# A change to a kernel

A Trainium2 kernel in raw Bass. Each change is traced through the code before it is run; then its result is given, and at the end why.

## The inputs

From the reference program:

~~~python
kernel_name = 'mk_gnn_resnorm_d4_gnn_r8_0df0b2'
~~~

The reference program's inputs, by name, type and shape:

~~~text
x: float32 [12500, 48]
src: int32 [400000]
dst: int32 [400000]
edge_attr_32: float32 [400000, 32]
edge_attr_40: float32 [400000, 40]
edge_weight: float32 [400000]
node_type_119: int32 [12500]
node_vec: float32 [12500]
L0_gnn_W1: float32 [128, 128]
L0_gnn_b1: float32 [128]
L0_gnn_W2: float32 [128, 48]
L0_gnn_b2: float32 [48]
L1_gnn_W: float32 [48, 48]
L1_gnn_b: float32 [48]
L2_gnn_W: float32 [48, 48]
L2_gnn_b: float32 [48]
L3_gnn_W1: float32 [48, 40]
L3_gnn_b1: float32 [48]
L3_gnn_W2: float32 [48, 48]
L3_gnn_b2: float32 [48]
L3_gnn_emb: float32 [119, 32]
L3_gnn_adaptW: float32 [32, 32]
L3_gnn_gamma: float32 [48]
L3_gnn_beta: float32 [48]
~~~

## The kernel

This version passes the check below. Parts that the changes do not touch are left out, as marked.

~~~python
import concourse.bass as bass
from concourse import mybir
from concourse.alu_op_type import AluOpType as ALU
from contextlib import ExitStack
import math
F32, BF16, F16, I32, I16 = mybir.dt.float32, mybir.dt.bfloat16, mybir.dt.float16, mybir.dt.int32, mybir.dt.int16
ACT = mybir.ActivationFunctionType
AX = mybir.AxisListType.X
ds = bass.ds
P = 128
CT = 5
NCH = 5
GT = CT * NCH
WN = 32
SPLIT = 3
WK = SPLIT * WN
WD = 6
SC = 3
ST = SC * CT
DT = GT - ST
GE = GT * P
CE = CT * P
F = 48
H0 = 128
EA, EB = 32, 40
NTYPE, G = 119, 32
BW = H0 + G
YW = F + G
F2 = 2 * F
LOW = 4096.0
BUILT = 5
MW = F + 1
CUTOFF = 6.0
LN_EPS = 1e-5
# ... lines 35 to 50 stand in the diff
        self.NT = e // P
        self.NG = e // GE
        assert self.NG * GE == e and self.NG <= P
        self.NB = -(-n // P)
        self.NP = self.NB * P
        self.NR = self.NP // WN
        assert self.NR <= ROUND_BIT
        assert sum(GROUPS) == self.NG
        self.begin = [sum(GROUPS[:q]) for q in range(PARTS)]
        self.TAIL = -(-(GROUPS[-1] * GT + self.NB) // RT)
        self.steps = GROUPS[1:] + (self.TAIL,)
        self.step0 = [sum(self.steps[:q]) for q in range(PARTS)]
        assert all(n * GT + self.NB <= k * RT for n, k in zip(GROUPS, self.steps))
        self.NS = sum(self.steps)
        self.ZT = -(-self.NS * RT // self.NG)
        self.TT = self.ZT * self.NG
        assert DT + 3 <= LINE
        assert P * self.TT < 1 << 24 and max(self.steps) <= P
        self.HB = self.NB // 2
        assert self.NB % 2 == 0 and self.HB * WD <= BANK and DT * WD <= P
        self.ND = -(-self.NP // WD)
        self.CB = max(k for k in range(1, 8) if self.NB % k == 0)
        self.NC = self.NB // self.CB
def links(eng, sem, base=0):
    count = [0]
    def link(ins):
        count[0] += 1
        ins.then_inc(sem, 1)
        eng.wait_ge(sem, base + count[0])
    return link
def bc(ap, shape):
    return ap.to_broadcast(shape)
def gnn(nc, a, out):
    pl = Plan(*a["size"])
    N, E, NT, NG, NB, NP = pl.N, pl.E, pl.NT, pl.NG, pl.NB, pl.NP
    def dram(name, shape, dt=F32):
        return nc.dram_tensor(name, shape, dt, kind="Internal").ap()
    d = dict(
# ... lines 89 to 98 left out
        htab=dram("htab", [NP, SPLIT, MW], BF16),
        gates=dram("gates", [P, NT, F]),
        hist=dram("hist", [P, PARTS, CT * NB]),
        order=dram("order", [P * pl.TT, OW]),
        blocks=dram("blocks", [pl.NS, len(RB) + 1, LINE], I32),
    )
    ctx = ExitStack()
    with ctx:
# ... lines 107 to 120 left out
            mult=sb("mult", [P, NB]),
# ... lines 122 to 125 left out
        assert 2 * NB * MW <= NP
        ps = ctx.enter_context(nc.psum_tensor("ps", [P, 8 * BANK], F32))
# ... lines 128 to 164 left out
def prologue(nc, pl, a, d, r, ps):
    NT, NG, E, NB = pl.NT, pl.NG, pl.E, pl.NB
# ... lines 167 to 171 left out
    bank = ps[:, :].rearrange("p (b c) -> p b c", c=BANK)
    with Stage(nc, "pro") as s:
# ... lines 174 to 236 left out
        def _(dve):
# ... lines 238 to 258 left out
            link(v.tensor_tensor(hi[:, :], hi[:, :], lo[:, :], ALU.subtract))
# ... lines 260 to 264 left out
            link(v.tensor_scalar(rnd[:, 1:2], rnd[:, 0:1], float(-WN), float(pl.NP), ALU.mult, ALU.add))
# ... lines 266 to 277 left out
            link(v.tensor_tensor(rowf[:, 2, :], rowf[:, 1, :], rowf[:, 0, :], ALU.subtract))
# ... lines 279 to 282 left out
            for c in range(4, NC):
                types(c)
                if c == 4:
# ... lines 286 to 288 left out
                    link(v.tensor_tensor(thi[:, :], thi[:, :], tlo[:, :], ALU.subtract))
                if c == 5:
                    link(v.tensor_reduce(tlim[:, 0:1], thi[:, :], AX, ALU.max))
                    link(v.tensor_scalar(tcount[:, 0:1], tlim[:, 0:1], float(2 ** 10 // WD + 1), None, ALU.mult))
                    link(v.tensor_copy(out1[:, DT:DT + 1], tcount[:, 0:1]))
                    link(v.tensor_scalar(out1[:, DT:DT + 1], out1[:, DT:DT + 1], 10, None, ALU.arith_shift_right))
                if c == 6:
                    link(v.tensor_copy(tcount[:, 0:1], out1[:, DT:DT + 1]))
                    link(v.tensor_scalar(tcount[:, 0:1], tcount[:, 0:1], 1.0, float(pl.ND), ALU.add, ALU.min))
                    link(v.tensor_tensor(tcount[:, 0:1], tcount[:, 0:1], rnd[:, 0:1], ALU.max))
                    link(v.tensor_scalar(tlim[:, 0:1], tcount[:, 0:1], float(-WD), float(pl.ND * WD), ALU.mult, ALU.add))
# ... lines 300 to 323 left out
        def _(act):
# ... lines 325 to 338 left out
            for c in range(NC):
                k = c % 2
                rows = slice(c * CN, (c + 1) * CN)
# ... lines 342 to 377 left out
def chunk_cols(c):
    return slice(c * CT, (c + 1) * CT)
def chunk_edges(c):
    return slice(c * CE, (c + 1) * CE)
def pass0(nc, pl, a, d, r, ps):
    NG, NB, NT = pl.NG, pl.NB, pl.NT
# ... lines 384 to 390 left out
    with Stage(nc, "l0") as s:
# ... lines 392 to 479 left out
        def _(dve):
# ... lines 481 to 492 left out
            def one_hot(g, c):
                v.tensor_tensor(lhs[0:WN, chunk_edges(c)], bc(nid[:, c:c + 1], [WN, CE]), dstb[:, ds((g % 2) * GE + c * CE, CE)], ALU.is_equal).then_inc(oht_ready, 1)
# ... lines 495 to 502 left out
            for part in range(PARTS):
              with dve.Fori(pl.begin[part], pl.begin[part] + GROUPS[part]) as g:
# ... lines 505 to 514 left out
                v.tensor_tensor(drel[:, :].rearrange("p (c t) -> p c t", t=CT), dcolf[:, :].rearrange("p (c t) -> p c t", t=CT),
                                bc(base.rearrange("p o c -> p c o"), [P, NCH, CT]), ALU.subtract).then_inc(self_rel, 1)
                v.tensor_copy(slof[:, :], slo[:, :]).then_inc(self_sd, 1)
                v.tensor_copy(shif[:, :], shi[:, :]).then_inc(self_sd, 1)
                def source_digits(c):
                    v.tensor_tensor(hlo[:, c, :, :], bc(count_row[:, None, :], [P, CT, P]),
                                    bc(slof[:, chunk_cols(c)].rearrange("p (t o) -> p t o", o=1), [P, CT, P]), ALU.is_equal)
                    v.tensor_tensor(hhi[:, c, :, :], bc(count_row[:, None, 0:NB], [P, CT, NB]),
                                    bc(shif[:, chunk_cols(c)].rearrange("p (t o) -> p t o", o=1), [P, CT, NB]), ALU.is_equal).then_inc(hs_ready, 1)
                def by_edge(steps, i):
                    dve.wait_ge(self_rel, steps)
                    dve.wait_ge(ohe_ready, i * 2 + 1)
                    v.tensor_tensor(ohe[:, :, :], bc(count_row[:, None, 0:WN], [P, GT, WN]),
                                    bc(drel[:, :].rearrange("p (t o) -> p t o", o=1), [P, GT, WN]), ALU.is_equal).then_inc(ohe_ready, 1)
                    dve.wait_ge(ohe_ready, i * 2 + 2)
                    v.tensor_copy(oheb[:, :, :, :].rearrange("p c t n -> p (c t) n"), ohe[:, :, :]).then_inc(ohe_ready, 1)
                with dve.Fori(0, rounds) as k:
# ... lines 532 to 545 left out
                    v.tensor_scalar(nid[:, :], nid[:, :], float(WN), None, ALU.add).then_inc(self_nid, 1)
# ... lines 547 to 558 left out
                with dve.Fori(0, rounds) as k:
                    w = before + k
                    v.tensor_tensor(drel[:, :], drel[:, :], bc(count_row[:, WN:WN + 1], [P, GT]), ALU.subtract).then_inc(self_rel, 1)
# ... lines 562 to 570 left out
              dve.wait_ge(hist_out, (part + 1) * 16)
              add = links(dve, self_hist, part * CT)
              v.tensor_copy(hist[:, :], hsrc).then_inc(hist_copied, 1)
              dve.wait_ge(hist_copied, part + 1)
# ... lines 575 to 578 left out
        def _(pe):
# ... lines 580 to 584 left out
            for part in range(PARTS):
              with pe.Fori(pl.begin[part], pl.begin[part] + GROUPS[part]) as g:
# ... lines 587 to 617 left out
                pe.wait_ge(hist_free, part + 1)
# ... lines 619 to 625 left out
        def _(act):
# ... lines 627 to 632 left out
            for part in range(PARTS):
              with act.Fori(pl.begin[part], pl.begin[part] + GROUPS[part]) as g:
# ... lines 635 to 643 left out
              act.wait_ge(hist_copied, part + 1)
              act.nop(nofuse=True)
              act.dma_start(d["hist"][:, part, :], hist[:, :]).then_inc(hist_out, 16)
            act.wait_ge(hist_out, (PARTS + 1) * 16)
# ... lines 648 to 653 left out
def per_block(column, count):
    return bc(column.rearrange("p (b o) -> p b o", o=1), [P, count, F])
def epilogue0(nc, pl, a, d, r, ps):
# ... lines 657 to 660 left out
    with Stage(nc, "e0") as s:
# ... lines 662 to 714 left out
        def _(pool):
# ... lines 716 to 718 left out
            def add_bias(c):
                b, k = runs[c]
                g.tensor_tensor(bias[:, c % 2, 0:k, :], bc(b2[:, None, :], [P, k, F]), per_block(r["indeg"][:, b:b + k], k), ALU.mult).then_inc(self_bias, 1)
# ... lines 722 to 730 left out
            for c in range(n + 1):
                if c < n:
                    scale_rows(c)
                if c:
# ... lines 735 to 738 left out
                    g.tensor_tensor(rest[:, (c - 1) % 2, 0:k, :], y[:, b:b + k, :], r["yhm"][:, b:b + k, 0:F], ALU.subtract).then_inc(rest_made, 1)
        @block.scalar
        def _(act):
# ... lines 742 to 744 left out
            for c in range(n + 5):
# ... lines 746 to 755 left out
                if c < n:
                    b, k = runs[c]
                    nc.scalar.activation(acc[0:F2, b * P:(b + k) * P], bc(none[0:F2, :], [F2, k * P]), ACT.Copy).then_inc(cleared, 1)
# ... lines 759 to 770 left out
        def _(dve):
# ... lines 772 to 788 left out
            link(v.tensor_tensor(rowf[:, 2, :], rowf[:, 1, :], rowf[:, 0, :], ALU.subtract))
# ... lines 790 to 803 left out
                b, k = runs[c]
                dve.wait_ge(sq_ready, c + 1)
                v.tensor_reduce(squares[:, b:b + k], sq[:, c % 2, 0:k, :], AX, ALU.add).then_inc(var_ready, 1)
            def scale(c):
                b, k = runs[c]
                xs = x[:, b:b + k, :]
                dve.wait_ge(std_ready, c + 1)
                v.reciprocal(rstd[:, b:b + k], std[:, b:b + k]).then_inc(self_v, 1)
                dve.wait_ge(self_v, c + 1)
                v.tensor_tensor(xs, xs, per_block(rstd[:, b:b + k], k), ALU.mult).then_inc(normed, 1)
            for c in range(n + 2):
                if c < n:
                    centre(c)
                if 1 <= c <= n:
                    variance(c - 1)
                if c >= 2:
                    scale(c - 2)
def load_bodies(eng, who, pl, r, g, starts=()):
    if f"{who}_bodies" not in r["regs"]:
        r["regs"][f"{who}_bodies"] = [eng.alloc_register(f"{who}_bodies{i}") for i in range(3)]
    regs = r["regs"][f"{who}_bodies"]
    eng.load(list(starts) + regs, r["meta1"][0:1, ds(g, 1), DT - len(starts):DT + 3])
    most = pl.NG * pl.ND
    if f"{who}_counts" not in r["kept"]:
        r["kept"][f"{who}_counts"] = [eng.alloc_register(f"{who}_counts{i}") for i in range(2)]
    counts = r["kept"][f"{who}_counts"]
    for count, reg in zip(counts, regs[1:]):
        eng.reg_alu(count, reg, 2 ** most.bit_length() - 1, ALU.bitwise_and)
    limits = [(1, pl.ND), (0, most), (0, most)]
    return [eng.snap(reg, min_val=lo, max_val=hi) for reg, (lo, hi) in zip([regs[0]] + counts, limits)]
def pass1(nc, pl, a, d, r, ps):
# ... lines 835 to 841 stand in the diff
    count_row = ps[:, 2 * BANK:2 * BANK + P]
    packed = ps[0:F2, 3 * BANK:3 * BANK + DT * WD]
    pair = [ps[:, (4 + 2 * k) * BANK:(6 + 2 * k) * BANK].rearrange("p (h x) -> p h x", x=BANK)[:, :, 0:HB * WD] for k in range(2)]
    turned = [ps[0:F, (6 + k) * BANK:(7 + k) * BANK] for k in range(2)]
    PB = BANK // NB
    totals = [ps[:, (4 + q // PB) * BANK + q % PB * NB:(4 + q // PB) * BANK + (q % PB + 1) * NB] for q in range(PARTS)]
    acc = r["acc"]
    LB = 4
    batches = [(b, min(LB, NB - b)) for b in range(0, NB, LB)]
    with Stage(nc, "l1") as s:
        ids = s.sb("ids", [P, 2, GT, 2], I32)
        sd = s.sb("sd", [P, 2, ST, 2], I32)
        rows = s.sb("rows", [P, 2, ST, F])
        ohe = s.sb("ohe", [P, ST, WN])
        nodes = s.sb("nodes", [P, GT])
        digits = s.sb("digits", [P, 2, GT], I32)
        far = s.sb("far", [P, ST + GT])
        near = s.sb("near", [P, DT])
        hi6 = s.sb("hi6", [P, DT])
        lo_d = s.sb("lo_d", [P, DT])
        base4 = s.sb("base4", [P, NG, SC])
        inside = s.sb("inside", [P, DT])
        key = s.sb("key", [P, 2, DT])
        iota_key = s.sb("iota_key", [P, NB * WD], F16)
        hlo = s.sb("hlo", [P, BUILT, P], BF16)
        okey = s.sb("okey", [P, BUILT, NB * WD], BF16)
        adj = s.sb("adj", [P, NB, DT * WD], F16)
        hot = s.sb("hot", [P, NCH, CT, NB], BF16)
        prod = s.sb("prod", [P, NCH, CT, NB])
        rank = s.sb("rank", [P, GT])
# ... lines 872 to 876 left out
        earlier = s.sb("earlier", [P, P], BF16)
        notearlier = s.sb("notearlier", [P, P], BF16)
        tile_p = s.sb("tile_p", [P, 1])
        tile_no = s.sb("tile_no", [P, RT])
        first_tile = s.sb("first_tile", [P, PARTS, NB])
        last_tile = s.sb("last_tile", [P, PARTS, NB])
        hist = s.sb("hist", [P, PARTS, CT * NB])
        begun = s.sb("begun", [MOST, PARTS, NB])
        block_no = s.sb("block_no", [MOST, PARTS, RT])
        blk = s.sb("blk", [MOST, PARTS, len(RB) + 1, LINE], I32)
        first_of = s.sb("first_of", [MOST, PARTS * len(RB)])
# ... lines 888 to 890 left out
        tiles = s.sb("tiles", [P, PARTS, NB], I32)
# ... lines 892 to 900 left out
        blk_ready, blk_out = s.sem("blk_ready"), s.sem("blk_out")
        first_found, blk_made = s.sem("first_found"), s.sem("blk_made")
# ... lines 903 to 906 left out
        def _(sp):
# ... lines 908 to 918 left out
            sp.wait_ge(blk_ready, RT + 1)
            for q, (step0, steps) in enumerate(zip(pl.step0, pl.steps)):
                sp.dma_start(d["blocks"][step0:step0 + steps, :, :], blk[0:steps, q, :, :]).then_inc(blk_out, 16)
            sp.wait_ge(blk_out, PARTS * 16)
# ... lines 923 to 945 left out
        def _(pool):
# ... lines 947 to 956 left out
            assert NG % 2 == 1
# ... lines 958 to 963 left out
        def _(dve):
# ... lines 965 to 978 left out
            prep(v.memset(blk[:, :, :, :], 0))
            prep(v.tensor_scalar(tile_p[:, :], r["iota_p"][:, :], float(RT), None, ALU.mult))
            prep(v.tensor_scalar(tile_no[:, :], r["iota_row"][:, 0:RT], tile_p[:, :], None, ALU.add))
            prep(v.tensor_scalar(base4[:, :, :], r["basef"][:, 0:NG, 0:SC], 4.0, None, ALU.mult))
            prep(v.tensor_scalar(r["dbase"][:, :, :], r["dbase"][:, :, :], 16.0, None, ALU.mult))
            for k in range(0, NB * WD, P):
                wide = min(P, NB * WD - k)
                prep(v.tensor_scalar(iota_key[:, k:k + wide], r["iota_row"][:, 0:wide], float(k + 1), None, ALU.add))
            done = 5 + -(-NB * WD // P)
            dve.wait_ge(totals_ready, 1)
            for q in range(PARTS):
                v.tensor_scalar(tiles[:, q, :], totals[q], float(P - 1), None, ALU.add).then_inc(self_prep, 1)
            dve.wait_ge(self_prep, done + PARTS)
            v.tensor_scalar(tiles[:, :, :], tiles[:, :, :], P.bit_length() - 1, None, ALU.arith_shift_right).then_inc(self_prep, 1)
            dve.wait_ge(self_prep, done + PARTS + 1)
            tilesf = prod[:, 0:2, :, :].rearrange("p c t b -> p (c t) b")[:, 0:PARTS, :]
            v.tensor_scalar(tilesf, tiles[:, :, :], 1.0, None, ALU.max).then_inc(self_prep, 1)
            dve.wait_ge(self_prep, done + PARTS + 2)
            for q in range(PARTS):
                v.tensor_tensor_scan(last_tile[:, q, :], ones[:, 0:NB], tilesf[:, q, :], 0.0, ALU.mult, ALU.add).then_inc(self_prep, 1)
            dve.wait_ge(self_prep, done + 2 * PARTS + 2)
            v.tensor_tensor(first_tile[:, :, :], last_tile[:, :, :], tilesf, ALU.subtract).then_inc(self_prep, 1)
            dve.wait_ge(self_prep, done + 2 * PARTS + 3)
            for q in range(PARTS):
                v.tensor_scalar(last_tile[0:1, q, :], first_tile[0:1, q, :], float(P), float(pl.step0[q] * RT * P), ALU.mult, ALU.add).then_inc(first_set, 1)
            dve.wait_ge(count_set, 1)
            dve.sem_inc(acc_added, 1)
            dve.wait_ge(none_set, 1)
            for q, (b, k) in enumerate(batches):
                if q >= 2:
                    dve.wait_ge(lone_turned, q - 1)
                v.tensor_tensor(lone[:, q % 2, 0:k, :], r["x"][:, b:b + k, :], per_block(has_none[:, b:b + k], k), ALU.mult).then_inc(lone_made, 1)
            starts = [dve.alloc_register(f"dense{t}") for t in range(DT)]
            places = [dve.alloc_register(f"place_d{t}") for t in range(DT)]
            spots = [dve.alloc_register(f"place_s{c}") for c in range(SC)]
            step, left, over = (dve.alloc_register(f"window_{k}") for k in ("step", "left", "over"))
            for reg in places + spots:
                dve.reg_mov(reg, 0)
            def add_sums(w):
                dve.wait_ge(acc_ready, w + 1)
                at = [dve.snap(reg, min_val=0, max_val=pl.NP - WN) for reg in spots] + [dve.snap(reg, min_val=0, max_val=pl.ND * WD - WD) for reg in places]
                for i in range(ADDS):
                    dve.wait_ge(acc_added, w * ADDS + i + 1)
# ... lines 1022 to 1028 stand in the diff
                v.tensor_copy(nodes[:, :], mine[:, :, 1]).then_inc(self_id, 1)
                v.tensor_scalar(digits[:, 0, :], mine[:, :, 0], P - 1, None, ALU.bitwise_and).then_inc(self_id, 1)
                v.tensor_scalar(digits[:, 1, :], mine[:, :, 0], P.bit_length() - 1, None, ALU.arith_shift_right).then_inc(self_id, 1)
                dve.wait_ge(self_id, g * 9 + 3)
                dve.sem_inc(ids_used, 1)
                v.tensor_copy(r["lof"][:, ds(g * GT, GT)], digits[:, 0, :]).then_inc(self_id, 1)
                v.tensor_copy(far[:, ST:ST + GT], digits[:, 1, :]).then_inc(self_id, 1)
                v.tensor_copy(lo_d[:, :], digits[:, 0, ST:GT]).then_inc(self_id, 1)
                v.tensor_scalar(hi6[:, :], digits[:, 1, ST:GT], float(WD), 1.0, ALU.mult, ALU.add).then_inc(self_id, 1)
# ... lines 1038 to 1044 stand in the diff
                starts32, rounds, _before, _last = load_group(dve, "dve", pl, r, g)
                bodies, before, last = load_bodies(dve, "dve", pl, r, g, starts)
                dve.reg_mov(step, 0)
                dve.reg_alu(left, rounds, WN, ALU.mult)
                dve.reg_alu(left, left, -WN, ALU.add)
                dve.wait_ge(self_id, g * 9 + 9)
                dve.nop(nofuse=True)
                with dve.Fori(0, bodies) as k:
                    w = before + k
                    dve.wait_ge(self_shift, w * 2 + 1)
                    v.scalar_tensor_tensor(inside[:, :], near[:, :], float(-16 * (WD - 1)), near[:, :], ALU.add, ALU.mult).then_inc(self_key, 1)
                    v.scalar_tensor_tensor(key[:, 0, :], near[:, :], 1.0 / 16, hi6[:, :], ALU.mult, ALU.add).then_inc(self_key, 1)
                    dve.wait_ge(self_key, w * 3 + 2)
                    v.scalar_tensor_tensor(key[:, 1, :], inside[:, :], 0.0, key[:, 0, :], ALU.is_le, ALU.mult).then_inc(self_key, 1)
                    dve.wait_ge(self_key, w * 3 + 3)
                    def one_hots(first, end):
                        for t in range(first, end):
                            dve.wait_ge(built, w * DT + t + 1)
                            v.tensor_scalar(hlo[:, t % BUILT, :], r["iota_row_bf"][:, :], lo_d[:, t:t + 1], None, ALU.is_equal)
                            v.tensor_scalar(okey[:, t % BUILT, :], iota_key[:, :], key[:, 1, t:t + 1], None, ALU.is_equal).then_inc(okey_ready, 1)
                    def blocks(c):
                        dve.wait_ge(rank_done, w * NCH + c + 1)
                        v.tensor_tensor(hot[:, c, :, :], bc(count_row[:, None, 0:NB], [P, CT, NB]),
                                        bc(far[:, ST + c * CT:ST + (c + 1) * CT].rearrange("p (t o) -> p t o", o=1), [P, CT, NB]), ALU.is_equal).then_inc(hot_ready, 1)
                    def counts(c):
                        dve.wait_ge(cum_ready, w * NCH + c + 1)
                        v.tensor_tensor(prod[:, c, :, :], cum, hot[:, c, :, :], ALU.mult).then_inc(cum_read, 1)
                    one_hots(0, 4)
                    blocks(0)
                    blocks(1)
                    one_hots(4, 7)
# ... lines 1076 to 1081 left out
                    v.tensor_tensor(ohe[:, :, :], bc(count_row[:, None, 0:4 * WN:4], [P, ST, WN]),
                                    bc(far[:, 0:ST].rearrange("p (t o) -> p t o", o=1), [P, ST, WN]), ALU.is_equal).then_inc(ohe_ready, 1)
                    counts(2)
                    for t in range(DT):
                        dve.reg_alu(places[t], starts[t], 0, ALU.add)
                        dve.reg_alu(starts[t], starts[t], WD, ALU.add)
                    for c in range(SC):
                        dve.reg_alu(spots[c], starts32[c], step, ALU.add)
                    dve.reg_alu(step, step, WN, ALU.add)
                    dve.reg_alu(over, step, -1, ALU.mult)
                    dve.reg_alu(over, over, left, ALU.add)
                    dve.reg_alu(over, over, 31, ALU.arith_shift_right)
                    dve.reg_alu(over, over, WN, ALU.bitwise_and)
                    dve.reg_alu(over, over, -1, ALU.mult)
                    dve.reg_alu(step, step, over, ALU.add)
                    blocks(4)
                    counts(3)
                    counts(4)
                    v.tensor_scalar(far[:, :], far[:, :], float(-4 * WN), None, ALU.add).then_inc(self_shift, 1)
                    v.tensor_scalar(near[:, :], near[:, :], float(-16 * WD), None, ALU.add).then_inc(self_shift, 1)
                    dve.wait_ge(cum_read, (w + 1) * NCH + 1)
                    done = v.tensor_reduce(rank[:, :], prod[:, :, :, :].rearrange("p c t b -> p (c t) b"), AX, ALU.add).then_inc(self_rank, 1)
                    dve.wait_ge(self_rank, w * 7 + 1)
                    v.tensor_copy(ranki[:, :], rank[:, :]).then_inc(self_rank, 1)
                    dve.wait_ge(self_rank, w * 7 + 2)
                    v.tensor_scalar(place[:, 0, :], ranki[:, :], P - 1, None, ALU.bitwise_and).then_inc(self_rank, 1)
                    v.tensor_scalar(place[:, 1, :], ranki[:, :], P.bit_length() - 1, None, ALU.arith_shift_right).then_inc(self_rank, 1)
                    dve.wait_ge(self_rank, w * 7 + 4)
                    v.tensor_copy(placef[:, :, :], place[:, :, :]).then_inc(self_rank, 1)
                    dve.wait_ge(self_rank, w * 7 + 5)
                    v.scalar_tensor_tensor(rowf[:, :], placef[:, 0, :], float(TT), placef[:, 1, :], ALU.mult, ALU.add).then_inc(self_rank, 1)
                    dve.wait_ge(self_rank, w * 7 + 6)
                    dve.nop(nofuse=True)
                    v.tensor_tensor(r["uidx"][:, ds(g * GT, GT)], rowf[:, :], r["uidx"][:, ds(g * GT, GT)], ALU.add).then_inc(self_rank, 1)
# ... lines 1116 to 1135 stand in the diff
        @block.tensor
        def _(pe):
            t_ = nc.tensor
            pe.sem_inc(row_free, SC)
            pe.sem_inc(group_done, 2)
            pe.sem_inc(rank_done, NCH)
            pe.sem_inc(built, BUILT)
            pe.sem_inc(packed_ready, 1)
            pe.sem_inc(acc_ready, 1)
            pe.wait_ge(ones_set, 1)
            pe.wait_ge(hist_in, 16)
            for q in range(PARTS):
                for j in range(CT):
                    done = t_.matmul(totals[q], ones[:, :], hist[:, q, j * NB:(j + 1) * NB], start=(j == 0), stop=(j == CT - 1))
            done.then_inc(totals_ready, 1)
            for q, (b, k) in enumerate(batches):
                pe.wait_ge(lone_made, q + 1)
                if q >= 2:
                    pe.wait_ge(lone_set, q - 1)
                for j in range(k):
                    done = t_.transpose(turned[q % 2][:, j * P:(j + 1) * P], lone[:, q % 2, j, :], r["ident"][:, :])
                done.then_inc(lone_turned, 1)
            pe.wait_ge(ones_set, 2)
            pe.wait_ge(lone_set, len(batches))
            pe.wait_ge(first_set, PARTS)
            def group(g, slot):
                bodies, before, _last = load_bodies(pe, "pe", pl, r, g)
                with pe.Fori(0, bodies) as k:
                    w = before + k
                    def build(first, end):
# ... lines 1166 to 1215 left out
            for part in range(PARTS):
                with pe.Fori(pl.begin[part], pl.begin[part] + 1) as g:
# ... lines 1218 to 1220 left out
                    t_.matmul(cum, ones[0:1, :], bc(last_tile[0:1, part:part + 1, :], [1, CT, NB]), start=True, stop=False, skip_group_check=True)
                    for j in range(1, CT):
                        t_.matmul(cumf[:, j * NB:CT * NB], ones[:, :], hist[:, part, 0:(CT - j) * NB], start=False, stop=False, skip_group_check=True)
                begin, slot = pl.begin[part], pl.begin[part] % 2
                with pe.Fori(0, GROUPS[part] // 2) as h:
                    group(begin + 2 * h, slot)
                    group(begin + 2 * h + 1, 1 - slot)
                if GROUPS[part] % 2:
                    with pe.Fori(begin + GROUPS[part] - 1, begin + GROUPS[part]) as g:
                        group(g, slot)
def epilogue1(nc, pl, a, d, r, ps):
# ... lines 1232 to 1235 left out
    with Stage(nc, "e1") as s:
        wt = s.sb("wt", [F2, F])
        part = s.sb("part", [F2, 1])
# ... lines 1239 to 1282 left out
        def _(pool):
            g = nc.gpsimd
            pool.wait_ge(p_high, 1)
            g.tensor_tensor(pt[:, :, :], pt[:, :, :], parts[:, :, 0, F:YW], ALU.subtract).then_inc(p_rest, 1)
            def take_high(c):
                b, k = runs[c]
                pool.wait_ge(high_made, c + 1)
                g.tensor_tensor(y[:, b:b + k, :], y[:, b:b + k, :], parts[:, b:b + k, 0, 0:F], ALU.subtract).then_inc(rest_made, 1)
            def take_mid(c):
                b, k = runs[c]
                pool.wait_ge(mid_made, c + 1)
                if c == 0:
                    pool.wait_ge(p_mid, 1)
                    g.tensor_tensor(parts[:, :, 2, F:YW], pt[:, :, :], parts[:, :, 1, F:YW], ALU.subtract).then_inc(p_rest, 1)
                    pool.wait_ge(p_rest, 2)
                g.tensor_tensor(parts[:, b:b + k, 2, 0:F], y[:, b:b + k, :], parts[:, b:b + k, 1, 0:F], ALU.subtract).then_inc(y_ready, 1)
# ... lines 1299 to 1337 left out
        def _(dve):
# ... lines 1339 to 1341 left out
            v.tensor_scalar(part[:, :], r["iota_p"][0:F2, :], float(F), None, ALU.is_lt).then_inc(w_set, 1)
            dve.wait_ge(w_set, 1)
            v.tensor_scalar(part[:, :], part[:, :], 1.0 - 1.0 / LOW, 1.0 / LOW, ALU.mult, ALU.add).then_inc(w_set, 1)
            dve.wait_ge(w_set, 2)
            dve.wait_ge(w_in, 48)
            v.tensor_scalar(wt[:, :], wt[:, :], part[:, :], None, ALU.mult).then_inc(w_set, 1)
# ... lines 1348 to 1350 left out
            def centre(c):
# ... lines 1352 to 1356 left out
                v.tensor_tensor(us, us, bc(b1[:, None, :], [P, k, F]), ALU.add).then_inc(shifted, 1)
# ... lines 1358 to 1385 left out
def load_slots(eng, who, r, blk, n, b):
    if who not in r["regs"]:
        r["regs"][who] = [eng.alloc_register(f"{who}{i}") for i in range(TEN)]
    regs = r["regs"][who]
    eng.load(regs, blk[0:1, ds(n % 2, 1), b, 0:TEN])
    return [eng.snap(reg, min_val=0, max_val=(TEN - 1) * MW) for reg in regs]
def scatter_pass(nc, pl, a, d, r, ps, layer):
    NG, NB, NT, TT = pl.NG, pl.NB, pl.NT, pl.TT
    READ0 = GROUPS[0]
# ... lines 1395 to 1397 left out
    pairs, singles, job0 = (GATES3 if gated else GATES2)
    JOBS = pairs + singles
    assert JOBS < READ0 and 2 * GATES2[0] + GATES2[1] == GATES3[2] and job0 + 2 * pairs + singles == (NG if gated else GATES3[2])
    EDGE = 32 if gated else 16
    spans = [(begin, end, many) for begin, end, many in ((0, pairs, 2), (pairs, JOBS, 1)) if end > begin]
# ... lines 1403 to 1409 left out
    LW = MW if gated else YW
    SET = NCH * LW
    look = [ps[:, c * BANK:c * BANK + CT * LW].rearrange("p (t f) -> p t f", f=LW) for c in range(NCH)]
    red = [ps[:, (NCH + k) * BANK:(NCH + k) * BANK + TEN * MW] for k in range(2)]
    count_row = ps[:, 7 * BANK:7 * BANK + P]
    first = [sum(RB[:b]) for b in range(len(RB))]
    WIDE = (NB - 1 + TEN) * MW
    STEP = len(RB)
    agg = r["agg"]
    order = d["order"].rearrange("(p t) f -> p t f", t=TT)
    LAST = len(RB) - 1
    with Stage(nc, f"l{layer}") as s:
# ... lines 1422 to 1429 left out
        ordb = [s.sb(f"ordb{b}", [P, RB[b], OW]) for b in range(len(RB))]
        assert len(set(RB)) == 1 and TEN <= LINE and STEP <= LINE
        blk = s.sb("blk", [1, 2, STEP + 1, LINE], I32)
        none = s.sb("none", [1, TEN * MW], BF16)
        ohs = [s.sb(f"ohs{b}", [P, RB[b], P]) for b in range(len(RB))]
# ... lines 1435 to 1449 left out
        ord_in = [s.sem(f"ord_in{b}") for b in range(len(RB))]
        blk_in = s.sem("blk_in")
        ohs_ready, red_ready, agg_added = s.sem("ohs_ready"), s.sem("red_ready"), s.sem("agg_added")
        if gated:
            gin = s.sb("gin", [P, 2, GT, F])
            gate = s.sb("gate", [P, GT, MW])
# ... lines 1456 to 1482 left out
        def _(sp):
            def load_order(n):
                sp.wait_ge(agg_added, n * STEP + 1)
                sp.wait_ge(blk_in, (n + 1) * 16)
                sp.nop(nofuse=True)
                sp.dma_start(blk[:, ds(n % 2, 1), :, :].rearrange("o q b k -> o (q b k)"), d["blocks"][ds(n, 1), :, :].rearrange("o b k -> o (b k)")).then_inc(blk_in, 16)
                for b in range(len(RB)):
                    sp.wait_ge(red_ready, n * len(RB) + b + 1)
                    sp.nop(nofuse=True)
                    sp.dma_start(ordb[b][:, :, :], order[:, ds(n * RT + first[b], RB[b]), :]).then_inc(ord_in[b], 16)
# ... lines 1493 to 1520 left out
            for begin, end, many in spans:
                with sp.Fori(begin, end) as g:
# ... lines 1523 to 1528 left out
            for part in range(1, PARTS):
                begin = pl.begin[part]
                with sp.Fori(begin, begin + 1) as g:
                    load_edges(g)
                    for c in range(NCH):
                        sp.wait_ge(sc[c], begin * CT * 16)
                    load_order(g - READ0)
                with sp.Fori(begin + 1, begin + GROUPS[part]) as g:
# ... lines 1537 to 1564 left out
        def _(dve):
# ... lines 1566 to 1568 left out
            dve.sem_inc(agg_added, STEP + 1)
# ... lines 1570 to 1578 left out
            for q in range(SPLIT):
                v.tensor_scalar(in_win[q * WN:(q + 1) * WN, :], r["iota_p"][q * WN:(q + 1) * WN, :], float(-q * WN), None, ALU.add)
# ... lines 1581 to 1585 left out
            def block_digits(n, b):
                lo = ordb[b][:, :, MW:OW]
                dve.wait_ge(ord_in[b], (n + 1) * 16)
                v.tensor_tensor(ohs[b][:, :, :], bc(count_row[:, None, :], [P, RB[b], P]), bc(lo, [P, RB[b], P]), ALU.is_equal).then_inc(ohs_ready, 1)
            if "first_block" not in r["regs"]:
                r["regs"]["first_block"] = [dve.alloc_register(f"first_block{b}") for b in range(STEP)]
            begins = r["regs"]["first_block"]
            def block_sums(n, b):
                if b == 0:
                    dve.wait_ge(blk_in, (n + 2) * 16)
                    dve.wait_ge(agg_zero, 2)
                    dve.load(begins, blk[0:1, ds(n % 2, 1), STEP, 0:STEP])
                dve.wait_ge(red_ready, n * STEP + b + 1 + STEP)
                dve.wait_ge(agg_added, n * STEP + b + STEP + 1)
                cols = agg[:, ds(dve.snap(begins[b], min_val=0, max_val=(NB - 1) * MW), TEN * MW)]
                v.tensor_tensor(cols, cols, red[b % 2], ALU.add).then_inc(agg_added, 1)
            def group(g, reading, late, head):
# ... lines 1603 to 1606 left out
                if gated:
                    mine = ds(g * GT, GT)
# ... lines 1609 to 1613 left out
                    v.tensor_tensor(cwa[:, :], cwg[:, :], r["adapt"][:, mine], ALU.mult).then_inc(coef_ready, 1)
                with dve.Fori(0, rounds) as k:
# ... lines 1616 to 1619 left out
                    for c in range(NCH):
                        dve.wait_ge(look_ready, m + c + 1)
                        v.tensor_tensor(oht[:, chunk_edges(c)], bc(nid[:, c:c + 1], [WK, CE]), dstb[:, ds((g % 2) * GE + c * CE, CE)], ALU.is_equal).then_inc(oht_ready, 1)
                    dve.wait_ge(oht_ready, m + NCH)
                    v.tensor_scalar(nid[:, :], nid[:, :], float(WN), None, ALU.add).then_inc(self_nid, 1)
                if gated and not reading:
                    dve.wait_ge(edge_in, (g + 1) * EDGE)
                    dve.wait_ge(coef_ready, g + 1)
                    v.tensor_tensor(gate[:, :, 0:F], gin[:, ds(g % 2, 1), :, :].rearrange("p o t f -> p (o t) f"),
                                    bc(cwg[:, :].rearrange("p (t o) -> p t o", o=1), [P, GT, F]), ALU.mult).then_inc(self_gate, 1)
                    dve.wait_ge(self_gate, g + 1)
                    v.tensor_tensor(gate[:, :, 0:F], gate[:, :, 0:F], bc(cwa[:, :].rearrange("p (t o) -> p t o", o=1), [P, GT, F]), ALU.add).then_inc(gate_ready, NCH)
                def take(c):
                    dve.wait_ge(look_ready, last * NCH + NCH + c + 1)
                    if gated:
                        dve.wait_ge(gate_ready, g * NCH + c + 1)
                        dve.wait_ge(u_ready, g * NCH + c + 1)
                        v.tensor_tensor(msg[:, chunk_cols(c), 0:MW], look[c], gate[:, chunk_cols(c), :], ALU.mult).then_inc(look_taken, 1)
# ... lines 1638 to 1645 left out
                for c in range(NCH):
                    take(c)
                    if reading and not head and c <= LAST:
                        block_digits(n, c)
                        if c == NCH - 1:
                            for b in range(NCH, len(RB)):
# ... lines 1652 to 1661 left out
                elif reading:
                    for b in range(LAST):
                        block_sums(n, b)
            with dve.Fori(0, READ0) as g:
                group(g, False, False, False)
            for part in range(1, PARTS):
                begin = pl.begin[part]
                with dve.Fori(begin, begin + 1) as g:
                    group(g, True, part > 1, True)
                with dve.Fori(begin + 1, begin + GROUPS[part]) as g:
                    group(g, True, True, False)
            with dve.Fori(NG - READ0, pl.NS) as n:
                block_digits(n, 0)
                block_sums(n - 1, LAST)
                for b in range(1, len(RB)):
                    block_digits(n, b)
                    block_sums(n, b - 1)
            block_sums(pl.NS - 1, LAST)
            if not gated:
                dve.wait_ge(logit_made, NG + 1)
        @block.tensor
        def _(pe):
            t = nc.tensor
            pe.sem_inc(look_ready, 5)
            pe.sem_inc(win_used, 2)
            pe.sem_inc(red_ready, len(RB))
            pe.sem_inc(z_ready, 2 * NCH)
            pe.wait_ge(zeros_set, 1)
            def block_reduce(n, b):
                pe.wait_ge(ohs_ready, n * len(RB) + b + 1)
                pe.wait_ge(ord_in[b], (n + 1) * 16)
                pe.wait_ge(blk_in, (n + 2) * 16)
                slots = load_slots(pe, "slot", r, blk, n, b)
                pe.wait_ge(agg_added, n * STEP + b + STEP)
                t.matmul(red[b % 2], none[:, 0:P], none[:, :], start=True, stop=False, skip_group_check=True)
                for k in range(TEN):
                    done = t.matmul(red[b % 2][:, ds(slots[k], MW)], ohs[b][:, k, :],
                                    ordb[b][:, k, 0:MW], start=False, stop=False, skip_group_check=True)
                done.then_inc(red_ready, 1)
            def make_hidden(g, many, i):
                pe.wait_ge(ea_in[i // NCH][i % NCH], (g + 1) * 16)
                pe.wait_ge(sil_ready, item0(g, many) + i + 1)
                t.matmul(zps, w1[:, :], eat[:, i // NCH, i % NCH, :], start=True, stop=True).then_inc(z_ready, 1)
            def make_gates(g, many, i):
                pe.wait_ge(sil_ready, item0(g, many) + i + 2)
                pe.wait_ge(made_copied, item0(g, many) + i + 1)
                for q in range(EV):
                    wide = F * min(2, CT - 2 * q)
                    done = t.matmul(gps[:, 2 * q * F:2 * q * F + wide], sil[:, i % 2, q * P:(q + 1) * P], w2[:, 0:wide], start=True, stop=True)
                done.then_inc(made_ready, 1)
            def jobs(g, many):
                make_hidden(g, many, 0)
                for i in range(many * NCH):
                    if i + 1 < many * NCH:
                        make_hidden(g, many, i + 1)
                    make_gates(g, many, i)
            def look_up(g):
                _starts, rounds, before, last_round = load_group(pe, "pe", pl, r, g)
                with pe.Fori(0, rounds) as k:
                    w = before + k
                    n = w * NCH
                    pe.wait_ge(win_in, (w + 1) * 16 * NCH)
                    for c in range(NCH):
                        pe.wait_ge(oht_ready, n + c + 1)
                        pe.wait_ge(look_zero, g * NCH + c + 1)
                        for j in range(CT):
                            done = t.matmul(look[c][:, j, :], oht[:, c * CE + j * P:c * CE + (j + 1) * P],
# ... lines 1729 to 1735 left out
            for begin, end, many in spans:
                with pe.Fori(begin + 1, end + 1) as g:
                    look_up(g)
                    jobs(g - 1, many)
            assert JOBS + 1 == READ0
            pe.wait_ge(made_copied, (2 * pairs + singles) * NCH + 1)
            with pe.Fori(READ0, NG) as g:
                look_up(g)
                for b in range(len(RB)):
                    block_reduce(g - READ0, b)
            with pe.Fori(NG - READ0, pl.NS) as n:
                for b in range(len(RB)):
                    block_reduce(n, b)
        @block.scalar
        def _(act):
# ... lines 1751 to 1794 left out
            def group(g, head, reading, end, many):
                _starts, _rounds, _before, last = load_group(act, "act", pl, r, g)
                def make_gates(c):
                    for t in range(c * CT, (c + 1) * CT):
                        done = nc.scalar.activation(gate[:, t, 0:F], gin[:, ds(g % 2, 1), t, :].rearrange("p o f -> p (o f)"), ACT.Identity,
                                                    bias=cwa[:, t:t + 1], scale=cwg[:, t:t + 1])
                    done.then_inc(gate_ready, 1)
                def begin(c):
                    if not head:
                        act.wait_ge(sc[c], g * (CT * 16))
                    cols = ds(g * GT + c * CT, CT)
                    if not gated:
                        act.wait_ge(look_ready, last * NCH + NCH + c + 1)
                        nc.scalar.activation(msg[:, chunk_cols(c), 0:F], look[c][:, :, 0:F], ACT.Copy)
                    nc.scalar.activation(msg[:, chunk_cols(c), MW:OW], r["lof"][:, cols].rearrange("p (t o) -> p t o", o=1), ACT.Copy)
                    nc.scalar.activation(uring[:, chunk_cols(c)], r["uidx"][:, cols], ACT.Copy).then_inc(u_ready, 1)
                def clear_look(c):
                    act.wait_ge(look_taken, g * NCH + c + 1)
                    nc.scalar.activation(look[c], bc(zero[:, :].rearrange("p (t f) -> p t f", f=1), [P, CT, LW]), ACT.Copy).then_inc(look_zero, 1)
                if gated and reading:
                    act.wait_ge(edge_in, (g + 1) * EDGE)
                    act.wait_ge(coef_ready, g + 1)
                    for c in range(NCH):
                        make_gates(c)
                begin(0)
                some_jobs(g - 1, many, 0)
                for c in range(1, NCH):
                    begin(c)
                    clear_look(c - 1)
                    some_jobs(g - 1, many, c)
                clear_look(NCH - 1)
                if gated and not end:
                    cut_weights(g + 1)
            with act.Fori(0, 1) as g:
                group(g, True, False, False, 0)
            for begin, end in ((0, WIDE // 2), (WIDE // 2, WIDE)):
                nc.scalar.activation(agg[:, begin:end], bc(zero[:, 0:1], [P, end - begin]), ACT.Copy).then_inc(agg_zero, 1)
            for begin, end, many in spans:
                with act.Fori(begin + 1, end + 1) as g:
                    group(g, False, False, False, many)
            with act.Fori(READ0, NG - 1) as g:
                group(g, False, True, False, 0)
            with act.Fori(NG - 1, NG) as g:
                group(g, False, True, True, 0)
# ... lines 1839 to 1841 left out
def epilogue2(nc, pl, a, d, r, ps):
# ... lines 1843 to 1847 left out
    with Stage(nc, "e2") as s:
        wt = s.sb("wt", [F2, F2])
        b1 = s.sb("b1", [P, F])
        sums = r["agg"][:, 0:NB * MW].rearrange("p (b f) -> p b f", f=MW)
        both = s.sb("both", [P, NB, F])
# ... lines 1853 to 1855 left out
        ht = s.sb("ht", [P, NB, MW])
        parts = s.sb("parts", [P, NB, SPLIT, MW], BF16)
# ... lines 1858 to 1908 left out
        def _(pool):
# ... lines 1910 to 1913 left out
            for c in range(n + 2):
# ... lines 1915 to 1917 left out
                    g.tensor_tensor(ht[:, b:b + k, 0:F], x[:, b:b + k, :], per_block(r["mult"][:, b:b + k], k), ALU.mult).then_inc(scaled, 1)
                if 1 <= c <= n:
                    b, k = runs[c - 1]
                    pool.wait_ge(high_made, c)
                    g.tensor_tensor(ht[:, b:b + k, :], ht[:, b:b + k, :], parts[:, b:b + k, 0, :], ALU.subtract).then_inc(rest_made, 1)
                if c >= 2:
                    b, k = runs[c - 2]
                    pool.wait_ge(mid_made, c - 1)
                    g.tensor_tensor(parts[:, b:b + k, 2, :], ht[:, b:b + k, :], parts[:, b:b + k, 1, :], ALU.subtract).then_inc(y_ready, 1)
        @block.scalar
        def _(act):
            act.wait_ge(eps_set, 1)
            for c in range(n + 5):
                if c < n:
                    b, k = runs[c]
                    cols = slice(0, k // 2 * P)
# ... lines 1934 to 1956 left out
        def _(dve):
# ... lines 1958 to 1960 left out
            v.tensor_copy(ht[:, :, F:MW], r["mult"][:, :].rearrange("p (b o) -> p b o", o=1)).then_inc(mult_set, 1)
            dve.wait_ge(w_in, 48)
            def centre(c):
# ... lines 1964 to 1968 left out
                v.tensor_tensor(us, us, bc(b1[:, None, :], [P, k, F]), ALU.add).then_inc(shifted, 1)
# ... lines 1970 to 1993 left out
def epilogue3(nc, pl, a, d, r, ps, out):
# ... lines 1995 to 1999 left out
    with Stage(nc, "e3") as s:
        gam = s.sb("gam", [P, F])
        bet = s.sb("bet", [P, F])
        both = r["agg"][:, 0:NB * MW].rearrange("p (b f) -> p b f", f=MW)
# ... lines 2004 to 2035 left out
        def _(pool):
            g = nc.gpsimd
            def shape(c):
# ... lines 2039 to 2041 left out
                g.tensor_tensor(hs, hs, bc(gam[:, None, :], [P, k, F]), ALU.mult).then_inc(self_g, 1)
                pool.wait_ge(self_g, c + 1)
                g.tensor_tensor(hs, hs, bc(bet[:, None, :], [P, k, F]), ALU.add).then_inc(affine, 1)
# ... lines 2045 to 2080 left out
        def _(dve):
            v = nc.vector
            v.memset(eps[:, :], LN_EPS).then_inc(eps_set, 1)
            def centre1(c):
                b, k = runs[c]
                hs, xs = h[:, b:b + k, :], x[:, b:b + k, :]
                v.tensor_scalar(tot[:, b:b + k], both[:, b:b + k, F:MW].rearrange("p b o -> p (b o)"), 1e-8, None, ALU.max).then_inc(totals, 1)
# ... lines 2088 to 2163 left out
        mult=np.pad(i["node_vec"], (0, pad)).reshape(-1, P).T,
# ... lines 2165 to 2179 left out
~~~

## The check

Each version is built for the chip and then run in the instruction-level simulator with its race detector on. The run must end, and the outputs must be finite and agree with the reference within bounds. A version can fail by a data race, a semaphore race, a deadlock, NaN or inf, wrong values, a read of memory that it has not written, or a refusal by the build. The simulator fills memory that was never written with NaN and refuses most reads of bytes that still belong to an earlier tile.

## Change 1, to the kernel above

~~~diff
--- before.py
+++ after.py
@@ -35,16 +35,16 @@
 BANK = 512
 AHEAD = 3
 ROUND_BIT = 512
-GROUPS = (40, 28, 20, 15, 12, 10)
+GROUPS = (54, 29, 17, 11, 8, 6)
 PARTS = len(GROUPS)
 OW = MW + 1
-RB = (10, 10, 10, 10)
+RB = (10, 10, 10, 10, 10)
 LINE = 16
 RT = sum(RB)
 TEN = RB[0]
 RUN = 10
-GATES2 = (39, 0, 0)
-GATES3 = (8, 31, 78)
+GATES2 = (19, 34, 0)
+GATES3 = (0, 53, 72)
 class Plan:
     def __init__(self, n, e):
         self.N, self.E = n, e
@@ -835,7 +835,7 @@
     NG, NB, TT, HB = pl.NG, pl.NB, pl.TT, pl.HB
     MOST = max(pl.steps)
     ADDS = SC + DT
-    assert GROUPS[0] == RT
+    assert RT <= GROUPS[0]
     hacc = ps[0:F, 0:SC * WN].rearrange("p (c n) -> p c n", n=WN)
     cumf = ps[:, BANK:BANK + CT * NB]
     cum = cumf.rearrange("p (t b) -> p t b", b=NB)
@@ -1022,7 +1022,7 @@
                     cols = acc[0:F, ds(at[i], WN)] if i < SC else acc[0:F2, ds(at[i], WD)]
                     more = hacc[:, i, :] if i < SC else packed[:, (i - SC) * WD:(i - SC + 1) * WD]
                     v.tensor_tensor(cols, cols, more, ALU.add).then_inc(acc_added, 1)
-            def group(g, part):
+            def group(g, numbering):
                 mine = ids[:, ds(g % 2, 1), :, :].rearrange("p o t k -> p (o t) k")
                 dve.wait_ge(ids_in, (g + 1) * 16)
                 dve.nop(nofuse=True)
@@ -1038,7 +1038,7 @@
                 v.scalar_tensor_tensor(near[:, :], nodes[:, ST:GT], 16.0, r["dbase"][:, ds(g, 1), :].rearrange("p o t -> p (o t)"), ALU.mult, ALU.subtract).then_inc(self_id, 1)
                 v.scalar_tensor_tensor(far[:, 0:ST].rearrange("p (c t) -> p c t", t=CT), nodes[:, 0:ST].rearrange("p (c t) -> p c t", t=CT), 4.0,
                                        bc(base4[:, ds(g, 1), :].rearrange("p o c -> p c o"), [P, SC, CT]), ALU.mult, ALU.subtract).then_inc(self_id, 1)
-                if part == 0:
+                if numbering:
                     v.tensor_tensor(begun[:, :, :], first_tile[0:MOST, :, :], bc(tile_no[0:MOST, ds(g, 1)].rearrange("p (q o) -> p q o", o=1), [MOST, PARTS, NB]), ALU.is_le).then_inc(self_blk, 1)
                     dve.wait_ge(self_blk, g + 1)
                     v.tensor_reduce(block_no[:, :, ds(g, 1)].rearrange("p q o -> p (q o)"), begun[:, :, :], AX, ALU.add).then_inc(blk_ready, 1)
@@ -1116,20 +1116,20 @@
                     dve.wait_ge(self_rank, w * 7 + 7)
                 dve.wait_ge(self_shift, last * 2 + 3)
             dve.wait_ge(lone_set, len(batches))
-            for part in range(PARTS):
-                if part == 1:
-                    dve.wait_ge(blk_ready, RT)
-                    tens = block_no[:, :, :].rearrange("p q (b k) -> p (q b) k", k=TEN)
-                    v.tensor_scalar(first_of[:, :], tens[:, :, 0], float(MW), None, ALU.mult).then_inc(first_found, 1)
-                    dve.wait_ge(first_found, 1)
-                    for q in range(PARTS):
-                        mine = slice(q * len(RB), (q + 1) * len(RB))
-                        v.scalar_tensor_tensor(blk[:, q, 0:len(RB), 0:TEN], tens[:, mine, :], float(MW), bc(first_of[:, mine].rearrange("p (b o) -> p b o", o=1), [MOST, len(RB), TEN]), ALU.mult, ALU.subtract)
-                        v.tensor_scalar(blk[:, q, len(RB), 0:len(RB)], first_of[:, mine], float(-MW), None, ALU.add).then_inc(blk_made, 1)
-                    dve.wait_ge(blk_made, PARTS)
-                    dve.sem_inc(blk_ready, 1)
-                with dve.Fori(pl.begin[part], pl.begin[part] + GROUPS[part]) as g:
-                    group(g, part)
+            with dve.Fori(0, RT) as g:
+                group(g, True)
+            dve.wait_ge(blk_ready, RT)
+            tens = block_no[:, :, :].rearrange("p q (b k) -> p (q b) k", k=TEN)
+            v.tensor_scalar(first_of[:, :], tens[:, :, 0], float(MW), None, ALU.mult).then_inc(first_found, 1)
+            dve.wait_ge(first_found, 1)
+            for q in range(PARTS):
+                mine = slice(q * len(RB), (q + 1) * len(RB))
+                v.scalar_tensor_tensor(blk[:, q, 0:len(RB), 0:TEN], tens[:, mine, :], float(MW), bc(first_of[:, mine].rearrange("p (b o) -> p b o", o=1), [MOST, len(RB), TEN]), ALU.mult, ALU.subtract)
+                v.tensor_scalar(blk[:, q, len(RB), 0:len(RB)], first_of[:, mine], float(-MW), None, ALU.add).then_inc(blk_made, 1)
+            dve.wait_ge(blk_made, PARTS)
+            dve.sem_inc(blk_ready, 1)
+            with dve.Fori(RT, NG) as g:
+                group(g, False)
             with dve.Fori(NG - 1, NG) as g:
                 _bodies, _before, last = load_bodies(dve, "dve", pl, r, g)
                 add_sums(last + 1)
~~~

### Trace

1. Hunks in order.
- Constants: `GROUPS` (40,28,20,15,12,10) becomes (54,29,17,11,8,6). `RB` goes from four tens to five, so RT is 50 and STEP = len(RB) is 5. `GATES2` and `GATES3` change. This touches the Plan, `d["blocks"]`, `d["order"]`, `blk`, `block_no`, `tile_no`, `ordb`, `ohs`, and the `red_ready`, `agg_added`, `ohs_ready` and `ord_in` counts.
- pass1 assert: `GROUPS[0] == RT` becomes `RT <= GROUPS[0]`.
- `group(g, part)` becomes `group(g, numbering)`, and its guard becomes `if numbering:`.
- The DVE part loop becomes `Fori(0, RT)`, the table building, then `Fori(RT, NG)`.

2. Plan asserts. The new sum is 54+29+17+11+8+6 = 125, as was the old one. Tile room: 1350+NB <= 1450, 725+NB <= 850, 425+NB <= 550, 275+NB <= 400 and 200+NB <= 300, so NB <= 100. The old constants already forced NB <= 100 (700+NB <= 800). The tail is ceil((150+NB)/50), at most 5, and covers itself by construction. NS is at most 76, and max(steps) = 29 <= P. With NS = 76, ZT = ceil(3800/125) = 31 and TT = 3875; 128*3875 = 496000 < 2^24. All asserts hold.

3. Gate constants. GATES2 (19,34,0): JOBS = 53 < 54, and 2*19+34 = 72 = GATES3[2]. GATES3 (0,53,72): 72+53 = 125 = NG. `assert JOBS + 1 == READ0` gives 54 = 54 in both layers. The spans are (0,19,2),(19,53,1) ungated and (0,53,1) gated. `item0` and the starting jobs are in left-out lines, so their use with an empty pair span is not visible here. The gated layer makes groups 72..124 in its first 54 groups, and group 72 is read after that.

4. Does pass1 number all tiles? With g from 0 to 49, `tile_no[0:MOST, ds(g, 1)]` and `block_no[:, :, ds(g, 1)]` stay inside RT = 50 columns. `self_blk` waits g+1 for g = 0, 25 and 49 against one increment per trip, so the counts agree. `blk_ready` then reaches 50, the table code passes `wait_ge(blk_ready, RT)`, and `sem_inc` makes 51, which SP awaits as `RT + 1`. `blk_made` gets PARTS = 6 increments. `tens` is [29, 30, 10], and each `mine` slice has 5 rows matching `blk[:, q, 0:5, 0:10]`. The descriptor row `blk[:, q, 5, 0:5]` exists because the tensor has len(RB)+1 = 6 rows.

5. Is g absolute in both new loops? `group` waits on `ids_in` (g+1)*16 and `self_id` g*9+..., and takes `before` from metadata. g runs 0..49 and then 50..124 without a gap. PE keeps its own part loop with begins 0, 54, 83, 100, 111, 119; slots come from begin % 2 and the odd remainder is handled. Only DVE's loop shape changed, and its printed waits use g or w, so regrouping loses none of them.

6. Scatter tables. `blk` is [1, 2, 6, 16] and `d["blocks"]` is [NS, 6, 16], so the shapes match. `ordb` and `ohs` each gain one buffer: 10*50*4 = 2000 bytes, and 10*128*4 = 5120 bytes at the helper's usual F32. The SBUF total cannot be formed from the printed lines. LAST is 4; `c <= LAST` covers c = 0..4, and `range(NCH, len(RB))` is empty, so every block gets digits.

7. PSUM slots of the reduction. `red` has two entries, banks 5 and 6. Both `block_reduce` and `block_sums` pick `red[b % 2]`. With STEP = 4 the running block number m = n*4+b had the same parity as b, so slots alternated across n. With STEP = 5 the slots are 0,1,0,1,0 and then 0 again: block (n,4) and block (n+1,0) both use bank 5. Is the second held until the first has been added?

8. Counts. DVE starts with `dve.sem_inc(agg_added, STEP + 1)`, which is 6, and each add gives +1. PE waits `pe.wait_ge(agg_added, n * STEP + b + STEP)`. For block m this is m+5, meaning m-1 adds finished, so blocks 0..m-2 are added. That protects a slot last used by m-2.
- First crossing, n=1, b=0: m = 5 and the wait is for 10, which is 4 adds, blocks 0..3. Block 4 sits in `red[0]` and is not covered.
- Middle, n=35, b=0: m = 175 and the wait is for 180, which is 174 adds, blocks 0..173. Block 174 = (34,4) is not covered.
- First tail trip, n=71, b=0: m = 355 and the wait is for 360, which is 354 adds, blocks 0..353. Block 354 = (70,4) is not covered.

9. Does another wait order it? `ohs_ready` for (71,0) comes from `block_digits(n, 0)`, which the printed tail loop issues before `block_sums(n - 1, LAST)`. DVE order therefore puts that signal ahead of the read of `red[0]`. `ord_in[0]` for n=71 depends on SP's `red_ready` >= 356 with base 5, that is 351 reductions finished, ending with (70,0); this is too early to help. The `blk_in` load waits on `agg_added` >= 356, which is 350 adds, also too early. `load_slots` only reads registers. None of these includes add 354.

10. Consequence. PE finishes `block_reduce(70,4)` into bank 5, passes every wait of (71,0), and issues `t.matmul(red[0], none..., start=True)` on the same bank. DVE, released by `red_ready`, executes `v.tensor_tensor(cols, cols, red[0], ALU.add)` for block 354. The two touch the same bytes on two engines with no semaphore between them. The Trainium skill's PSUM page says a TensorE write and a VectorE read of one bank and quadrant at once raise a collision and are not arbitrated. PE's in-order queue says nothing about DVE's read.

11. Could the two sides stay apart by value waits further on? DVE's `block_sums(71,0)` waits on `red_ready` and on its own adds, which holds DVE and not PE. The remaining reuses inside one n (b and b+2) are covered by step 8. The order of (n,4) in the main groups is partly in left-out lines, but the tail loop is fully printed and suffices.

12. Weighing. No printed assert refuses the build, and pass1 and the gate split count out. The fault certain from the printed lines is the unordered reuse of PSUM `red[0]` between block (n,4) and block (n+1,0), caused by an odd STEP with slot b % 2. Wrong sums could follow, but the race detector should meet the unordered pair first. The forecast is a data race in the scatter pass of layer 2.

Verdict before the run: it fails with a data race (chance of passing: 4 in 100).

### Result

The version failed with a data race.

~~~text
PsumBankConflict: PSUM bank conflict (core 0): PE WRITE(ps) and the earlier DVE READ(ps) both use PSUM bank 5, partitions 0-31, and nothing orders them: the earlier instruction is DVE instruction #16738 and engine PE is only synchronized with DVE instructions through #16737.
Prior Instruction I-17831 : DVE TensorTensor out=[dt.float32@acc_set:R[DVE_tmp_17834][[12546, 128], [1, 490]]] in=[dt.float32@acc_set:R[DVE_tmp_17834][[12546, 128], [1, 490]], dt.float32@ps_set+2560:[[4096, 128], [1, 490]]] op=AluOpType.add  update:S[l2_agg_added]++1
Current Instruction I-19242 :  PE Matmult wait:S[l2_agg_added]>=R[PE_tmp_19239] out=[dt.float32@ps_set+2560:[[4096, 128], [1, 490]]] in=[dt.bfloat16@l2_none_set:[[490, 1], [1, 490]], dt.bfloat16@l2_none_set:[[490, 1], [1, 128]]] start_tensor_calc=True stop_tensor_calc=False tile_size=(32, 128) tile_position=(0, 0) 
~~~

## Trying a fix

Steps 7 to 10 found this. DVE #16738 is the add reading bank 5, `red[0]`; PE is ordered only through #16737, and its wait on `l2_agg_added` is one add short. With `STEP` 5, block (n,0) must also await the add of (n-1,4). The shared function serves both layers.

~~~diff
--- before.py
+++ after.py
@@ -1693,5 +1693,5 @@
                 pe.wait_ge(blk_in, (n + 2) * 16)
                 slots = load_slots(pe, "slot", r, blk, n, b)
-                pe.wait_ge(agg_added, n * STEP + b + STEP)
+                pe.wait_ge(agg_added, n * STEP + b + STEP + (STEP % 2 if b == 0 else 0))
                 t.matmul(red[b % 2], none[:, 0:P], none[:, :], start=True, stop=False, skip_group_check=True)
                 for k in range(TEN):
~~~

For b = 0 the wait becomes n * STEP + 6, which counts all 5n earlier adds, block (n-1,4) included; later blocks already have their slots covered. At n = 0 the initial 6 satisfies it. In the printed tail DVE adds (n-1,4) without needing reduction (n,0), so no cycle arises. The main groups likely behave alike, but their left-out order carries a small deadlock risk, and another fault of the new split may have been hidden. Chance of passing: 86 in 100.

The patched version passed the check.

The run confirms that the check finds no race and no deadlock left, in the printed tail or in the main groups whose order the forecast took as likely from left-out lines. It was not run on a chip. The patch cures the fault: at b = 0 PE waits for one more add, the one that frees `red[0]`. It gives up only the unsafe overlap of block (n,0) with that add, and keeps the whole change.

## Why change 1 failed

A slot picked by `b % 2` alternates across n only while `STEP` is even. A wait that leaves the newest add uncounted is enough for a slot last used two blocks back, and not for one last used by the block just before. In the passing kernel `STEP` = 4 kept the first case true. The slot and count rule comes from the code. That the chip does not arbitrate such a pair, raises `PSUM_COLLISION` and returns wrong reads comes from the Trainium skill's PSUM page; a chip would be harmed when the two overlap.

The trace in hindsight. The forecast was right. Steps 7 and 8 decided it: the parity break at an odd STEP, and a wait that leaves the last add uncovered. Recounted, m = 5 needs 10 (4 adds), m = 175 needs 180 (174 adds) and m = 355 needs 360 (354 adds), all as written.

Step 9 is false in "`load_slots` only reads registers": it runs `eng.load(regs, blk[0:1, ...])`, filling registers from the SBUF tile `blk`. It adds no wait, so the finding stands.

Step 6 assumed the helper's F32 default and formed no SBUF total. Step 3 left `item0` open and step 11 left the main-group order partly open. The patched version's pass settles the space doubt for the build, and shows that the check finds no fault in the new gate split, the numbering loop or the main-group order.

To carry over. When a change alters how many blocks make up one step and a buffer slot is picked by the block's index within the step, check which slot follows which across the step boundary; with two slots this is a check of parity. Recount whether the reuse wait covers the slot's true last reader.
